# A change to a kernel

A Trainium2 kernel in raw Bass. Each change is traced through the code before it is run; then its result is given, and at the end why.

## The inputs

From the reference program:

~~~python
kernel_name = 'mk_gps_d4_gnn_r16_3df359'
~~~

The reference program's inputs, by name, type and shape:

~~~text
x: float32 [512, 768]
src: int32 [16384]
dst: int32 [16384]
L0_gnn_W1: float32 [768, 6144]
L0_gnn_a_src1: float32 [8, 768]
L0_gnn_a_dst1: float32 [8, 768]
L0_gnn_b1: float32 [6144]
L0_gnn_W2: float32 [6144, 768]
L0_gnn_a_src2: float32 [1, 768]
L0_gnn_a_dst2: float32 [1, 768]
L0_gnn_b2: float32 [768]
L0_mix_ln1_g: float32 [768]
L0_mix_ln1_b: float32 [768]
L0_mix_qkv_w: float32 [768, 2304]
L0_mix_qkv_b: float32 [2304]
L0_mix_w_orf: float32 [12, 64, 384]
L0_mix_proj_w: float32 [768, 768]
L0_mix_proj_b: float32 [768]
L0_mix_ln2_g: float32 [768]
L0_mix_ln2_b: float32 [768]
L0_mix_fc1_w: float32 [768, 3072]
L0_mix_fc1_b: float32 [3072]
L0_mix_fc2_w: float32 [3072, 768]
L0_mix_fc2_b: float32 [768]
L0_ffn_input_ids: int32 [1, 128]
L0_ffn_gate_w: float32 [768, 8]
L0_ffn_gate_bias: float32 [8]
L0_ffn_w1: float32 [8, 768, 192]
L0_ffn_w2: float32 [8, 192, 768]
L0_ffn_w3: float32 [8, 768, 192]
L0_ffn_w1s: float32 [768, 192]
L0_ffn_w2s: float32 [192, 768]
L0_ffn_w3s: float32 [768, 192]
L1_gnn_W1: float32 [768, 768]
L1_gnn_a_src1: float32 [8, 96]
L1_gnn_a_dst1: float32 [8, 96]
L1_gnn_b1: float32 [768]
L1_gnn_W2: float32 [768, 768]
L1_gnn_a_src2: float32 [1, 768]
L1_gnn_a_dst2: float32 [1, 768]
L1_gnn_b2: float32 [768]
L1_mix_ln_gamma: float32 [768]
L1_mix_ln_beta: float32 [768]
L1_mix_w_qkv: float32 [2304, 768]
L1_mix_w_proj: float32 [768, 768]
L1_mix_b_proj: float32 [768]
L1_ffn_fc1_w: float32 [192, 768]
L1_ffn_fc1_b: float32 [192]
L1_ffn_fc2_w: float32 [768, 192]
L1_ffn_fc2_b: float32 [768]
L1_ffn_gate_pair: float32 [6, 2, 768]
L1_ffn_atom_in_w: float32 [5, 192, 768]
L1_ffn_atom_in_b: float32 [5, 192]
L1_ffn_atom_out_w: float32 [5, 768, 192]
L1_ffn_atom_out_b: float32 [5, 768]
L1_ffn_balance_bias: float32 [6, 2]
L2_gnn_W: float32 [768, 768]
L2_gnn_b: float32 [768]
L2_mix_Wq: float32 [768, 768]
L2_mix_bq: float32 [768]
L2_mix_Wk: float32 [768, 768]
L2_mix_bk: float32 [768]
L2_mix_Wv: float32 [768, 768]
L2_mix_bv: float32 [768]
L2_mix_Wo: float32 [768, 768]
L2_mix_bo: float32 [768]
L2_ffn_shared_gate: float32 [768, 1536]
L2_ffn_shared_up: float32 [768, 1536]
L2_ffn_shared_down: float32 [1536, 768]
L2_ffn_routed_gate: float32 [3, 768, 1536]
L2_ffn_routed_up: float32 [3, 768, 1536]
L2_ffn_routed_down: float32 [3, 1536, 768]
L2_ffn_router_w: float32 [768, 3]
L2_ffn_routing_bias: float32 [3]
L3_gnn_W: float32 [768, 768]
L3_gnn_b: float32 [768]
L3_mix_qkv_w: float32 [768, 2304]
L3_mix_qkv_b: float32 [2304]
L3_mix_proj_w: float32 [768, 768]
L3_mix_proj_b: float32 [768]
L3_mix_fc1_w: float32 [768, 3072]
L3_mix_fc1_b: float32 [3072]
L3_mix_fc2_w: float32 [3072, 768]
L3_mix_fc2_b: float32 [768]
L3_mix_ln1_w: float32 [768]
L3_mix_ln1_b: float32 [768]
L3_mix_ln2_w: float32 [768]
L3_mix_ln2_b: float32 [768]
L3_ffn_router_w: float32 [768, 8]
L3_ffn_w1: float32 [8, 768, 192]
L3_ffn_b1: float32 [8, 192]
L3_ffn_w2: float32 [8, 192, 768]
L3_ffn_b2: float32 [8, 768]
~~~

## The kernel

This version passes the check below. Parts that the changes do not touch are left out, as marked.

~~~python
from contextlib import ExitStack, contextmanager
import concourse.bass as bass
import numpy as np
from concourse import mybir
F32 = mybir.dt.float32
F32R = mybir.dt.float32r
BF16 = mybir.dt.bfloat16
I32 = mybir.dt.int32
I16 = mybir.dt.int16
ALU = mybir.AluOpType
ACT = mybir.ActivationFunctionType
AX_X = mybir.AxisListType.X
P = 128
N = 512
D = 768
KC = D // P
NT = N // P
# ... lines 18 to 22 left out
GAT = 8
# ... lines 24 to 39 left out
COL = {}
# ... lines 41 to 49 left out
class Side:
# ... lines 51 to 53 left out
    def due(self, sem, k=1):
        n = self.seen[sem.name] = self.seen.get(sem.name, 0) + k
        return n if self.i is None else self.i * self.per.get(sem.name, 0) + n
    def coming(self, sem):
        n = self.seen.get(sem.name, 0) + 1
        return n if self.i is None else self.i * self.per.get(sem.name, 0) + n
    def step(self, ins):
        ins.then_inc(self.own, 1)
        self.eng.wait_ge(self.own, self.due(self.own))
    @contextmanager
    def loop(self, what, n):
        key = f"{what}/{self.name}"
        self.per = self.events.get(key, {})
        before, held = dict(self.seen), dict(self.pending)
# ... lines 68 to 120 left out
def build(nc, t, out, only=None, LOOP_EVENTS={}):
# ... lines 122 to 129 left out
    ctx = ExitStack()
    with ctx:
        def sb(name, shape, dt=F32, where=ctx):
            return where.enter_context(nc.sbuf_tensor(name, shape, dt))
        def sem(name):
            return ctx.enter_context(nc.semaphore(name))
        raw = sb("raw", [P, 2, 3, KC, P])
        w_hi = sb("w_hi", [P, 2, 3, KC, P], F32R)
        w_lo = sb("w_lo", [P, 2, 3, KC, P], F32R)
# ... lines 139 to 150 stand in the diff
        u_lo = sb("u_lo", [P, KC, 2 * GAT], F32R)
        ident_r = sb("ident_r", [P, P], F32R)
        row = sb("row", [P, N])
        rows = sb("rows", [P, 2, D])
# ... lines 155 to 159 left out
        counts = sb("counts", [P, NT, N], I16)
        no_edge = sb("no_edge", [P, NT, N], BF16)
        junk = sb("junk", [1, 16])
        ident = sb("ident", [P, P])
        ones = sb("ones", [P, P])
# ... lines 165 to 167 left out
        al = sb("al", [P, 2, NT, GAT])
        gat_v = sb("gat_v", [P, 4, NT, GAT])
        gat_r = sb("gat_r", [P, 2, NT, 8])
        gat_inv = sb("gat_inv", [P, 2, NT])
        with ExitStack() as s:
            e_hi = sb("e_hi", [P, NT, N], F32R, s)
            e_lo = sb("e_lo", [P, NT, N], F32R, s)
        with ExitStack() as s:
            edge_w = [sb(f"edge_w{u}", [P, NT, N], F32, s) for u in range(2)]
# ... lines 177 to 191 left out
        with ExitStack() as s:
            k_n = sb("k_n", [P, 2, NT, P], F32, s)
            v_n = sb("v_n", [P, 2, NT, P + 2], F32, s)
            q_t = sb("q_t", [P, 2, N], F32, s)
# ... lines 196 to 198 left out
        with ExitStack() as s:
            gate_s = sb("gate_s", [P, 12, NT, 8], F32, s)
            comb_n = sb("comb_n", [P, NT, 16], F32, s)
            with ExitStack() as s2:
                comb_t = sb("comb_t", [16, N], F32, s2)
                sel = sb("sel", [16, 3 * D], F32, s2)
                sel_now = sb("sel_now", [16, D], F32, s2)
            with ExitStack() as s2:
# ... lines 207 to 211 left out
        ps = ctx.enter_context(nc.psum_tensor("ps", [P, 8, N], F32))
        scr_n = scr[:, :, :].rearrange("p k n -> p (k n)").rearrange("p (m d) -> p m d", m=NT)
        hidden = exp_1[0]
# ... lines 215 to 231 stand in the diff
            n = W1_EARLY + slot + slot // 4
            return [m for m in ((n, n + 1) if slot % 4 == 3 else (n,)) if m < GAT * KC]
        def v_at(group, m):
            u = 4 * group + m
            v = w1_ring[:, :, :].rearrange("p a d -> p (a d)")[:, u * 396:u * 396 + 396] if u < 7 else scr[:, 2, 0:396]
            return v.rearrange("p (h c) -> p h c", h=6)
        head_n = [v[:, :, :].rearrange("p k n -> p (k n)")[:, 0:2 * GAT * C2].rearrange(
            "p (m h c) -> p m h c", m=2, h=GAT) for v in head_f]
        loaded, edges_in, rows_in, sel_in = (sem(n) for n in ("loaded", "edges_in", "rows_in", "sel_in"))
        orf_in = [sem(f"orf_in{b}") for b in range(2)]
        k2_made, q2_made = sem("k2_made"), sem("q2_made")
        setup_done = sem("setup_done")
        hot_made, hot_used = sem("hot_made"), sem("hot_used")
        pool_done = sem("pool_done")
        raw_in = [sem(f"raw_in{b}") for b in range(6)]
        w_high, w_split, w_used = sem("w_high"), sem("w_split"), sem("w_used")
        raw_used = sem("raw_used")
        tile_for = {"act": sem("tile_for_act"), "dve": sem("tile_for_dve")}
        bank_free = {r: [sem(f"bank_free_by_{r}{b}") for b in range(8)] for r in ("act", "dve")}
        act_to_dve, act_to_pe = sem("act_to_dve"), sem("act_to_pe")
        dve_to_act, dve_to_pe = sem("dve_to_act"), sem("dve_to_pe")
        rows_free, orf_free = sem("rows_free"), sem("orf_free")
        act_own, dve_own = sem("act_own"), sem("dve_own")
# ... lines 255 to 260 stand in the diff
        logits_out, row_terms, row_sets = sem("logits_out"), sem("row_terms"), sem("row_sets")
        exps_merged, inv_made = sem("exps_merged"), sem("inv_made")
# ... lines 263 to 265 left out
        def _(sp):
# ... lines 267 to 272 left out
            for n, (first, count, whole, before) in enumerate(stretches):
# ... lines 274 to 277 left out
                freed, freed_turns = raw_used if whole else w_split, before + count
                with sp.Fori(1, count) as i:
                    for b in range(6):
                        sp.wait_ge(freed, i * 6 + (before * 6 + b - 5))
                        load(i + first, b)
        @block.gpsimd
        def _(pool):
# ... lines 285 to 288 left out
            pool.iota(iota[:, :], pattern=[[1, N]], base=0, channel_multiplier=0).then_inc(setup_done, 1)
            pool.memset(ones[:, :], 1.0).then_inc(setup_done, 1)
# ... lines 291 to 309 left out
        def _(pe):
# ... lines 311 to 316 left out
            def done(mm, b, reader):
                mm.then_inc(tile_for[reader], 1)
                S.pending[b] = reader
# ... lines 320 to 426 left out
            def norm(since=None):
# ... lines 428 to 437 left out
                for j in range(KC):
                    pe.wait_ge(act_to_pe, S.due(act_to_pe))
# ... lines 440 to 448 left out
            def first_norm(e):
# ... lines 450 to 457 left out
                if e % 2 == 0 and 0 <= j < KC:
                    if j == 0:
                        use(7)
                    pe.wait_ge(act_to_pe, S.due(act_to_pe))
# ... lines 462 to 503 left out
            def x_to_nodes(units):
                for u in units:
                    half, w = divmod(u, KC)
# ... lines 507 to 709 left out
            def experts(X, what, n, per_chunk):
                def expert(first):
                    turn_t(X, "act", normed, last=False)
                    if first:
                        combine_rows()
                    pe.wait_ge(dve_to_pe, S.due(dve_to_pe))
                    if not per_chunk:
                        use(6)
                        done(pe.matmul(ps[:, 6], sel_now[:, 0:P], comb_t[:, :], start=True, stop=True), 6, "dve")
                    for g in range(2):
                        for j in range(3):
                            blocks()
                            f = 3 * g + j
                            tile_t(f, g, j, X, "dve")
                            if per_chunk:
                                use(6)
                                done(pe.matmul(ps[:, 6], sel_now[:, f * P:f * P + P], comb_t[:, :], start=True, stop=True),
                                     6, "dve")
                            blocks_used(1, False)
                    turn_t(H, "dve", chunks_due())
                expert(True)
                with S.loop(what, n - 1):
                    expert(False)
# ... lines 733 to 770 left out
            def gat_logits():
                pe.wait_ge(u_split, S.due(u_split))
                use(6)
                for k in range(KC):
                    pe.wait_ge(dve_to_pe, plain[k])
                    mm = mm3(ps[0:2 * GAT, 6], u_hi[:, k], u_lo[:, k], A[0][:, k], A[1][:, k], k == 0, k == KC - 1)
# ... lines 777 to 782 left out
            def gat_source(h):
# ... lines 784 to 787 left out
                done(pe.matmul(ps[:, b], gat_sel[0:16, h], row[0:16, :], start=True, stop=True), b, "dve")
            def gat_targets(half, b):
                pe.wait_ge(row_terms, half + 1)
                use(b)
                for m in range(NT):
                    mm = pe.transpose(ps[0:8, b, m * P:m * P + P], gat_r[:, half, m], ident[:, :])
                done(mm, b, "dve")
            def gat_head_rows(h):
                pe.wait_ge(row_sets, h // 4 + 1)
                for r in range(2):
                    b = (6 if h % 2 else 2) + r
                    use(b)
                    if owed[0]:
# ... lines 801 to 813 stand in the diff
                            mm = mm3(ps[:, b, 0:384].rearrange("p (j c) -> p j c", j=3), A[0][:, k, c], A[1][:, k, c],
                                     w_hi[:, g, :, k], w_lo[:, g, :, k], k == 0, k == KC - 1)
# ... lines 816 to 818 left out
            def gat_product(h):
                b = h % 2
                use(b)
                for k in range(NT):
                    pe.wait_ge(dve_to_pe, S.due(dve_to_pe))
                for m in range(NT):
                    for k in range(NT):
                        mm = pe.matmul(ps[:, b, m * P:m * P + C2], e_one[h % 4](k)[:, m * P:m * P + P],
                                       head_n[k // 2][:, k % 2, h], start=k == 0, stop=k == NT - 1, skip_group_check=True)
                done(mm, b, "dve")
                S.pending[b] = "act"
# ... lines 830 to 897 left out
            if part("mix1"):
                since = linear_attention(B, "attention1")
                gat_logits()
                def beside_projection(f, half=False):
                    if (f, half) == (4, True):
                        gat_source(4)
                        gat_source(5)
                    if (f, half) == (5, True):
                        gat_targets(0, 1)
                    if (f, half) == (5, False):
                        gat_source(6)
                        gat_source(7)
                        gat_head_rows(0)
# ... lines 911 to 917 left out
                        gat_source(3)
                turn_t(H, "dve", since, last=False, behind_chunk=behind_chunk, after=beside_projection,
# ... lines 920 to 935 stand in the diff
                acc_n = acc[:, :, :].rearrange("p k n -> p (k n)").rearrange("p (m d) -> p m d", m=NT)
                transposes(lambda m, j: acc_n[:, m, j * P:j * P + P], "act")
# ... lines 938 to 942 left out
            if part("ffn1"):
# ... lines 944 to 950 left out
                def class_gates():
                    pe.wait_ge(dve_to_pe, S.due(dve_to_pe))
                    for k in range(KC):
                        mm = pe.matmul(ps[:, 6, 0:30], ones[:, :], aux[:, k % 4, (k // 4) * 32:(k // 4) * 32 + 30],
# ... lines 955 to 984 left out
                for f in range(KC):
                    use(f)
                    for k in range(2):
                        if f == 0:
                            pe.wait_ge(act_to_pe, S.due(act_to_pe))
# ... lines 990 to 1039 left out
            if part("ffn3"):
# ... lines 1041 to 1060 left out
                for n in range(3):
                    for f in range(KC):
                        q = 6 * n + f
                        whole_block(turn + n, f)
                        if q < 16:
                            use(f)
                            c = slice(64 * (q // 2), 64 * (q // 2) + 64)
                            for k in range(KC):
                                if q == 0:
                                    pe.wait_ge(act_to_pe, S.due(act_to_pe))
# ... lines 1071 to 1076 left out
                for n in range(3):
                    if n == 0:
                        pe.wait_ge(act_to_pe, S.due(act_to_pe))
# ... lines 1080 to 1098 left out
                pe.wait_ge(act_to_pe, S.due(act_to_pe))
# ... lines 1100 to 1103 left out
        def _(act):
# ... lines 1105 to 1107 left out
            def freed(ins, b):
                ins.then_inc(bank_free["act"][b], 1)
                act.wait_ge(bank_free["act"][b], S.due(bank_free["act"][b]))
            def mark(sem):
                marks[0] = (marks[0] + 1) % 7
                act.activation(junk[:, marks[0]:marks[0] + 1], ones[0:1, 0:1], ACT.Copy).then_inc(sem, 1)
# ... lines 1114 to 1126 left out
            def norm(src, dst, X, beta=None):
                for j in range(KC):
# ... lines 1129 to 1131 left out
                    act.activation(aux[:, j % 4], scr[:, j], ACT.Square).then_inc(act_to_pe, 1)
                act.wait_ge(dve_to_act, S.due(dve_to_act))
                act.activation(row[:, :], row[:, :], ACT.Sqrt).then_inc(act_to_dve, 1)
                if X:
                    for j in range(KC):
                        act.wait_ge(dve_to_act, S.due(dve_to_act))
                        bias = {"bias": col(beta, j)} if beta else {}
                        act.activation(X[0][:, j], dst[:, j], ACT.Identity, **bias).then_inc(act_to_dve, 1)
            def norm_twice(beta):
                for j in range(KC):
# ... lines 1142 to 1144 left out
                    act.activation(aux[:, j % 4], scr[:, j], ACT.Square).then_inc(act_to_pe, 1)
# ... lines 1146 to 1149 left out
                for j in range(KC):
                    act.wait_ge(dve_to_act, S.due(dve_to_act))
                    act.activation(B[0][:, j], acc[:, j], ACT.Identity, bias=col(beta, j)).then_inc(act_to_dve, 1)
# ... lines 1153 to 1165 left out
            def edge_weights():
                act.wait_ge(tile_for["act"], S.due(tile_for["act"], 2))
                for m in range(NT):
# ... lines 1169 to 1172 left out
                    e2 = act.activation(aux[:, q + 1], ps[:, 3], ACT.Exp, bias=nv[:, 3, m:m + 1])
                    if m < NT - 1:
                        e2.then_inc(act_to_dve, 1)
                    else:
                        freed(e2, 3)
# ... lines 1178 to 1180 left out
            def head_output(bias, from_psum=False):
                for s in range(KC + 1):
                    if s < KC:
# ... lines 1184 to 1190 left out
                        act.activation(aux[:, q], src, ACT.Exp, bias=bias(s))
                        r = act.activation(aux[:, q + 1], src, ACT.Relu, bias=bias(s))
# ... lines 1193 to 1197 left out
                    if s >= 1:
                        act.wait_ge(dve_to_act, S.due(dve_to_act))
                        act.activation(H[0][:, s - 1], scr[:, s - 1], ACT.Identity, bias=-1.0).then_inc(act_to_dve, 1)
# ... lines 1201 to 1207 stand in the diff
            def next_w1(used):
                for n in used:
                    if n + W1_RING < GAT * KC:
                        act.wait_ge(w1_free, n + 2)
                        load_w1(n + W1_RING)
                    if n % KC == KC - 1 and n // KC + 2 < GAT:
                        act.wait_ge(w1_free, n + 2)
                        load_u_rows(n // KC + 2)
            def first_w1():
                act.wait_ge(w1_free, 1)
# ... lines 1218 to 1224 left out
            def gelu_turn(i, slots=True):
                for j in range(KC):
                    if j == 3 and not slots:
                        act.wait_ge(w1_free, GAT * KC + 1)
                        act.copy(u_hi[:, :, :], u_all[:, :, :]).then_inc(u_high, 1)
                    act.wait_ge(tile_for["act"], S.due(tile_for["act"]))
                    S.step(act.activation(ps[:, j], ps[:, j], ACT.Gelu_apprx_tanh, bias=col("L0_mix_fc1_b", i * KC + j)))
# ... lines 1232 to 1234 left out
                if slots:
                    for j in range(KC):
# ... lines 1237 to 1255 stand in the diff
                freed(e2, b + 1)
                act.wait_ge(bank_free["act"][b], S.due(bank_free["act"][b]))
                mark(act_to_dve)
            def gat_scaled(h):
                accn = acc[:, :, :].rearrange("p k n -> p (k n)").rearrange("p (m d) -> p m d", m=NT)
                act.wait_ge(inv_made, h + 1)
                for m in range(NT):
                    ins = act.activation(accn[:, m, h * C1:h * C1 + C1], ps[:, h % 2, m * P:m * P + C1], ACT.Identity,
                                         scale=gat_inv[:, h % 2, m:m + 1])
                freed(ins, h % 2)
# ... lines 1266 to 1268 left out
            def head_weights(h):
                act.wait_ge(tile_for["act"], S.due(tile_for["act"], 2))
                for m in range(NT):
                    q = 2 * (m % 2)
                    e1 = act.activation(aux[:, q], ps[:, 6], ACT.Exp, bias=al[:, 0, m, h:h + 1])
                    if m == NT - 1:
                        freed(e1, 6)
                    e2 = act.activation(aux[:, q + 1], ps[:, 7], ACT.Exp, bias=nv[:, 3, m:m + 1])
                    if m < NT - 1:
                        e2.then_inc(exps_made, 1)
# ... lines 1279 to 1287 left out
            def head_elu(h):
                for s in range(KC + 1):
                    if s < KC:
# ... lines 1291 to 1293 left out
                        act.activation(ps[:, s], ps[:, s], ACT.Relu, bias=b).then_inc(act_to_dve, 1)
                    if s >= 1:
                        act.wait_ge(dve_to_act, S.due(dve_to_act))
                        act.activation(H[0][:, s - 1], ps[:, s - 1], ACT.Identity, bias=-1.0).then_inc(act_to_dve, 1)
            def x_nodes():
                for u in range(2 * KC):
                    half, w = divmod(u, KC)
# ... lines 1301 to 1359 left out
            def experts(what, n):
                with S.loop(what, n) as i:
                    gated_high(KC)
# ... lines 1363 to 1368 left out
            def router_exp():
                act.wait_ge(dve_to_act, S.due(dve_to_act))
                act.activation(gate_s[:, 1], gate_s[:, 0], ACT.Exp).then_inc(act_to_dve, 1)
# ... lines 1372 to 1383 left out
            if "mix0" in parts:
# ... lines 1385 to 1397 left out
                for h in range(GAT):
                    head_elu(h)
                    if h + 1 < GAT:
                        aggregate_high()
                    if h + 2 < GAT:
# ... lines 1403 to 1409 left out
            if "ffn0" in parts:
                load_rows(ROW_L1)
# ... lines 1412 to 1417 stand in the diff
                S.step(act.activation(gate_s[:, 4], gate_s[:, 3], ACT.Ln))
                mark(act_to_dve)
# ... lines 1420 to 1428 stand in the diff
                gated_high(2)
            norm_twice("L1_mix_ln_beta")
            if "mix1" in parts:
                load_rows(ROW_KV1)
# ... lines 1433 to 1448 stand in the diff
                load_rows(ROW_L1B)
                act.wait_ge(dve_to_act, S.due(dve_to_act))
                features_n()
                edge_weights()
            if "ffn1" in parts:
# ... lines 1454 to 1461 left out
                act.activation(rt[:, 3, 0:6], rt[:, 2, 0:6], ACT.Exp).then_inc(act_to_dve, 1)
                act.activation(junk[:, 7:8], ones[0:1, 0:1], ACT.Gelu)
                for q in range(2):
                    act.wait_ge(tile_for["act"], S.due(tile_for["act"]))
                    freed(act.activation(scr[:, q], ps[:, q], ACT.Gelu, bias=col("L1_ffn_in_b", q)), q)
                    mark(act_to_pe)
# ... lines 1468 to 1480 left out
            if "ffn2" in parts:
                norm(x, acc, A)
                act.wait_ge(dve_to_act, S.due(dve_to_act))
                act.activation(gate_s[:, 2, :, 0:3], gate_s[:, 1, :, 0:3], ACT.Exp, scale=-1.0).then_inc(act_to_dve, 1)
# ... lines 1485 to 1496 left out
            if "ffn3" in parts:
# ... lines 1498 to 1507 left out
                act.activation(gate_s[:, 2], gate_s[:, 1], ACT.Exp).then_inc(act_to_dve, 1)
# ... lines 1509 to 1513 left out
                for q in range(16):
                    act.wait_ge(tile_for["act"], S.due(tile_for["act"]))
                    c, c0 = slice(q % 8 * 64, q % 8 * 64 + 64), 64 * (q // 2)
                    freed(act.activation(hidden[:, q // 8, c], ps[:, q % 6, c0:c0 + 64], ACT.Gelu_apprx_tanh,
                                         bias=col("L3_ffn_b1", q)), q % 6)
# ... lines 1519 to 1535 left out
        def _(dve):
# ... lines 1537 to 1540 left out
            def freed(ins, b):
                ins.then_inc(bank_free["dve"][b], 1)
                dve.wait_ge(bank_free["dve"][b], S.due(bank_free["dve"][b]))
            def mark(sem):
                marks[0] = (marks[0] + 1) % 7
                dve.memset(junk[:, 8 + marks[0]:9 + marks[0]], 0.0).then_inc(sem, 1)
# ... lines 1547 to 1549 left out
            def low(X, j, v, beta=None):
                dve.wait_ge(act_to_dve, S.due(act_to_dve))
                if beta:
                    dve.scalar_tensor_tensor(out=X[1][:, j], in0=v, scalar=col(beta, j), in1=X[0][:, j], op0=ALU.add,
                                             op1=ALU.subtract).then_inc(dve_to_pe, 1)
                    return
                dve.tensor_tensor(X[1][:, j], v, X[0][:, j], ALU.subtract).then_inc(dve_to_pe, 1)
# ... lines 1557 to 1676 left out
            def diagonals(v, block):
                dve.tensor_tensor(aux[:, :, block * P:block * P + P], ident[:, :].unsqueeze(1).to_broadcast([P, NT, P]),
                                  v.unsqueeze(2).to_broadcast([P, NT, P]), ALU.mult).then_inc(dve_to_pe, 1)
# ... lines 1680 to 1696 left out
            def edge_weights():
                def low_e(m):
                    dve.tensor_tensor(e_lo[:, m], scr[:, m], e_hi[:, m], ALU.subtract).then_inc(dve_to_pe, 1)
# ... lines 1700 to 1715 left out
            def head_output(from_psum=False):
                for s in range(KC + 2):
# ... lines 1718 to 1727 left out
                    if s >= 2:
                        j = s - 2
                        dve.wait_ge(act_to_dve, S.due(act_to_dve))
                        dve.scalar_tensor_tensor(out=H[1][:, j], in0=scr[:, j], scalar=-1.0, in1=H[0][:, j], op0=ALU.add,
                                                 op1=ALU.subtract).then_inc(dve_to_pe, 1)
            def attention_vectors(blocks):
                for n in blocks:
# ... lines 1735 to 1737 left out
                    dve.wait_ge(w1_in[n % W1_RING], (n // W1_RING + 1) * 16)
# ... lines 1739 to 1743 left out
                    ins.then_inc(w1_free, 1)
                    dve.wait_ge(w1_free, n + 2)
            def head_diag(v, block):
                dve.tensor_tensor(diag[:, :, block * P:block * P + P], ident[:, :].unsqueeze(1).to_broadcast([P, NT, P]),
                                  v.unsqueeze(2).to_broadcast([P, NT, P]), ALU.mult).then_inc(diag_made, 1)
# ... lines 1749 to 1766 left out
            def head_low(m):
                if m != NT - 2:
                    dve.wait_ge(exps_made, S.due(exps_made))
                dve.tensor_tensor(e_lo[:, m], scr[:, m], e_hi[:, m], ALU.subtract).then_inc(e_split, 1)
# ... lines 1771 to 1854 left out
            def performer():
# ... lines 1856 to 1885 left out
                def out_low(c):
                    dve.wait_ge(act_to_dve, S.due(act_to_dve))
                    dve.tensor_tensor(H[1][:, c], aux[:, 3], H[0][:, c], ALU.subtract).then_inc(dve_to_pe, 1)
# ... lines 1889 to 1918 left out
            def linear_attention(what, eps):
# ... lines 1920 to 1925 left out
                with S.loop(what, 3) as i:
# ... lines 1927 to 1958 left out
                    for g in range(2):
                        dve.wait_ge(act_to_dve, S.due(act_to_dve))
                        f = bass.ds(2 * i + g, 1)
                        dve.tensor_tensor(H[1][:, f].rearrange("p o n -> p (o n)"), aux[:, 2 + g],
                                          H[0][:, f].rearrange("p o n -> p (o n)"), ALU.subtract).then_inc(dve_to_pe, 1)
# ... lines 1964 to 1973 left out
            def experts(what, n, limit, per_chunk, beside=None):
                def expert(i):
                    dve.tensor_copy(sel_now[:, :], sel[:, bass.ds(i * D, D)]).then_inc(dve_to_pe, 1) if per_chunk else \
                        dve.tensor_copy(sel_now[:, 0:P], sel[:, bass.ds(i * P, P)]).then_inc(dve_to_pe, 1)
                    if not per_chunk:
                        dve.wait_ge(tile_for["dve"], S.due(tile_for["dve"]))
                        freed(dve.tensor_copy(row[:, :], ps[:, 6]), 6)
                    if beside:
                        beside(2 * i)
                    for j in range(KC):
                        if per_chunk:
                            clamped(j, j, limit)
                        else:
                            dve.wait_ge(tile_for["dve"], S.due(tile_for["dve"]))
                            freed(dve.tensor_tensor(scr[:, j], scr[:, j], ps[:, j], ALU.mult), j)
                            dve.tensor_tensor(scr[:, j], scr[:, j], row[:, :], ALU.mult).then_inc(dve_to_act, 1)
                        if j >= 1:
                            low(H, j - 1, scr[:, j - 1])
                    low(H, KC - 1, scr[:, KC - 1])
                    if beside:
                        beside(2 * i + 1)
                    add_t(x)
                if beside:
                    for i in range(n):
                        expert(i)
                else:
                    with S.loop(what, n) as i:
                        expert(i)
            def gat_vectors(blocks):
# ... lines 2003 to 2012 stand in the diff
                            S.step(ins)
                    ins.then_inc(w1_free, 1)
                    dve.wait_ge(w1_free, GAT_W1 + 2 + k)
                if KC - 1 in blocks:
                    mark(rows_free)
            most, total, top, src_02 = (gat_v[:, n] for n in range(4))
# ... lines 2019 to 2034 left out
            def gat_terms(half):
                c = slice(4 * half, 4 * half + 4)
# ... lines 2037 to 2039 left out
                dve.tensor_tensor(gat_r[:, half, :, 0:4], al[:, 1, :, c], top[:, :, c], ALU.subtract)
                S.step(dve.scalar_tensor_tensor(out=gat_r[:, half, :, 4:8], in0=al[:, 1, :, c], scalar=0.2, in1=top[:, :, c],
                                                op0=ALU.mult, op1=ALU.subtract))
# ... lines 2043 to 2056 stand in the diff
                        dve.wait_ge(exps_merged, S.due(exps_merged))
                        dve.scalar_tensor_tensor(out=e, in0=e, scalar=1.0, in1=counts[:, m - 1], op0=ALU.min, op1=ALU.mult)\
                           .then_inc(dve_to_pe, 1)
            def gat_inverse(h):
                inv = gat_inv[:, h % 2]
                dve.wait_ge(tile_for["dve"], S.due(tile_for["dve"]))
                S.step(dve.tensor_scalar(inv, ps[:, h % 2, :].rearrange("p (m c) -> p m c", m=NT)[:, :, C1], 1e-16, None, ALU.add))
                dve.reciprocal(inv, inv).then_inc(inv_made, 1)
# ... lines 2065 to 2071 left out
            def best(src, eq, mask):
                S.step(dve.tensor_reduce(nv[:, 8], src, AX_X, ALU.max))
                S.step(dve.tensor_tensor(eq, src, nv[:, 8, :].unsqueeze(2).to_broadcast(list(src.shape)), ALU.is_equal))
                S.step(dve.scalar_tensor_tensor(out=eq, in0=eq, scalar=-100.0, in1=gate_s[:, 11, :, 0:src.shape[2]],
                                                op0=ALU.mult, op1=ALU.add))
                S.step(dve.tensor_reduce(nv[:, 8], eq, AX_X, ALU.min))
                S.step(dve.tensor_tensor(mask, eq,
                                         nv[:, 8, :].unsqueeze(2).to_broadcast(list(src.shape)), ALU.is_equal))
            def numbers():
                for e in range(8):
                    dve.memset(gate_s[:, 11, :, e:e + 1], float(e))
# ... lines 2083 to 2086 left out
            def router_logits(n):
                dve.wait_ge(tile_for["dve"], S.due(tile_for["dve"]))
                freed(dve.tensor_copy(row[0:n, :], ps[0:n, 6]), 6)
# ... lines 2090 to 2096 stand in the diff
                best(rank, tmp, mask)
                S.step(dve.tensor_tensor(two, two, mask, ALU.add))
                S.step(dve.tensor_tensor(two, two, score, ALU.mult))
                S.step(dve.tensor_reduce(nv[:, 9], two, AX_X, ALU.add))
                S.step(dve.tensor_scalar(nv[:, 9], nv[:, 9], 1e-6 if n == 8 else 0.0, None, ALU.max))
# ... lines 2102 to 2107 stand in the diff
            dve.wait_ge(edges_in, 32)
            dve.wait_ge(setup_done, n_setup)
# ... lines 2110 to 2126 left out
            if "mix0" in parts:
# ... lines 2128 to 2145 left out
                dve.tensor_tensor(u_lo[:, :, :], u_all[:, :, :], u_hi[:, :, :], ALU.subtract).then_inc(u_split, 1)
# ... lines 2147 to 2166 left out
                for h in range(GAT):
# ... lines 2168 to 2174 left out
                    for u in range(2 * NT):
# ... lines 2176 to 2180 left out
                        if h + 1 == GAT and u >= NT:
# ... lines 2182 to 2185 left out
                for m in range(NT):
                    dve.wait_ge(act_to_dve, S.due(act_to_dve))
                    dve.tensor_tensor(bn[1][:, m], accn[:, m], bn[0][:, m], ALU.subtract)
# ... lines 2189 to 2191 left out
            if "ffn0" in parts:
# ... lines 2193 to 2195 left out
                S.step(dve.tensor_scalar(gate_s[:, 1], gate_s[:, 0], -1.0, None, ALU.mult))
                dve.tensor_tensor(gate_s[:, 1], gate_s[:, 1], gate_s[:, 0], ALU.max).then_inc(dve_to_act, 1)
                dve.wait_ge(act_to_dve, S.due(act_to_dve))
                dve.tensor_scalar(gate_s[:, 3], gate_s[:, 2], 1.0, None, ALU.add).then_inc(dve_to_act, 1)
                dve.wait_ge(act_to_dve, S.due(act_to_dve))
                dve.scalar_tensor_tensor(out=gate_s[:, 5], in0=gate_s[:, 0], scalar=0.0, in1=gate_s[:, 4], op0=ALU.max,
                                         op1=ALU.add).then_inc(dve_to_act, 1)
                dve.wait_ge(act_to_dve, S.due(act_to_dve))
# ... lines 2204 to 2215 stand in the diff
                for j in range(2):
                    low(H, j, scr[:, j])
# ... lines 2218 to 2237 left out
            if "gnn1" in parts:
                gat_maxima(6)
                gat_maxima(7)
                gat_terms(1)
# ... lines 2242 to 2250 stand in the diff
                features_n(lambda m: terms(sn, m))
                source_row()
# ... lines 2253 to 2258 left out
            if "ffn1" in parts:
                norm(x, acc, None, 1e-5)
                g3 = small[:, :, GP:GP + 12]
                for k in range(KC):
                    o = aux[:, k % 4, (k // 4) * 32:(k // 4) * 32 + 30]
                    xk = acc[:, k, 0:NCLS]
                    dve.tensor_tensor(o[:, 0:12].rearrange("p (n r) -> p n r", r=2), g3[:, k].rearrange("p (n r) -> p n r", r=2),
                                      xk.unsqueeze(2).to_broadcast([P, NCLS, 2]), ALU.mult)
# ... lines 2267 to 2301 left out
                bias = COL["L1_ffn_in_b"] + 2
# ... lines 2303 to 2411 left out
def weight_stream(v, parts):
# ... lines 2413 to 2438 left out
    if "gnn0" in parts:
        w1, w2 = v["L0_gnn_W1"], v["L0_gnn_W2"]
# ... lines 2441 to 2509 left out
def lay_out(v, parts):
# ... lines 2511 to 2517 left out
    rows = np.zeros((NROWS, 2, D), np.float32)
    rows[0:8, 0], rows[0:8, 1] = v["L0_gnn_a_src1"], v["L0_gnn_a_dst1"]
    rows[ROW_L0B, 0], rows[ROW_L0B, 1] = v["L0_gnn_a_src2"][0], v["L0_gnn_a_dst2"][0]
    rows[ROW_L1, 0], rows[ROW_L1, 1] = v["L1_gnn_a_src1"].reshape(D), v["L1_gnn_a_dst1"].reshape(D)
    rows[ROW_L1B, 0], rows[ROW_L1B, 1] = v["L1_gnn_a_src2"][0], v["L1_gnn_a_dst2"][0]
    rows[ROW_KV0] = v["L0_mix_qkv_b"].reshape(3, D)[1:]
    rows[ROW_KV2, 0], rows[ROW_KV2, 1] = v["L2_mix_bk"], v["L2_mix_bv"]
    rows[ROW_KV3] = v["L3_mix_qkv_b"].reshape(3, D)[1:]
# ... lines 2526 to 2560 left out
~~~

## The check

Each version is built for the chip and then run in the instruction-level simulator with its race detector on. The run must end, and the outputs must be finite and agree with the reference within bounds. A version can fail by a data race, a semaphore race, a deadlock, NaN or inf, wrong values, a read of memory that it has not written, or a refusal by the build. The simulator fills memory that was never written with NaN and refuses most reads of bytes that still belong to an earlier tile.

## Change 1, to the kernel above

~~~diff
--- before.py
+++ after.py
@@ -139,12 +139,16 @@
         x = sb("x", [P, KC, N])
         acc = sb("acc", [P, KC, N])
         scr = sb("scr", [P, KC, N])
+        with ExitStack() as s:
+            aux_r = sb("aux_r", [P, 4, N], F32R, s)
         aux = sb("aux", [P, 4, N])
         with ExitStack() as s:
             A, B, H = ((sb(f"{n}_hi", [P, KC, N], F32R, s), sb(f"{n}_lo", [P, KC, N], F32R, s)) for n in "ABH")
         exp_02, head_f, exp_1 = ((sb(f"{n}_0", [P, KC, N]), sb(f"{n}_1", [P, KC, N])) for n in ("exp_02", "head_f", "exp_1"))
         with ExitStack() as s:
             x_n = sb("x_n", [P, NT, D], F32R, s)
+        with ExitStack() as s:
+            ring_r = sb("ring_r", [P, 4, D], F32R, s)
         w1_ring = sb("w1_ring", [P, 4, D])
         u_all = sb("u_all", [P, KC, 2 * GAT])
         u_hi = sb("u_hi", [P, KC, 2 * GAT], F32R)
@@ -215,17 +219,19 @@
         counts_f = exp_02[0]
         spread = w1_ring[:, :, :].rearrange("p a d -> p (a d)")[:, 0:NT * N].rearrange("p (m n) -> p m n", m=NT)
         elu_exp = exp_02[1]
+        gat_sel_r = ring_r[:, :, :].rearrange("p a d -> p (a d)")[:, NT * N:NT * N + GAT * P].rearrange("p (h c) -> p h c", h=GAT)
+        gat_set = aux_r[0:8, :, :]
         gat_sel = w1_ring[:, :, :].rearrange("p a d -> p (a d)")[:, NT * N:NT * N + GAT * P].rearrange("p (h c) -> p h c", h=GAT)
         e_one = [lambda m: edge_w[0][:, m], lambda m: exp_1[0][:, m], lambda m: exp_1[1][:, m], lambda m: spread[:, m]]
-        e_slope = [lambda m: edge_w[1][:, m], lambda m: exp_1[m // 2][:, 4 + m % 2], lambda m: exp_02[0][:, m],
-                   lambda m: exp_02[1][:, m]]
-        slope_of = [0, 1, 0, 1, 2, 3, 0, 1]
+        e_slope = [lambda m: edge_w[1][:, m], lambda m: exp_1[m // 2][:, 4 + m % 2]]
         GAT_W1 = GAT * KC
         x_n_lo = A[0][:, :, :].rearrange("p k n -> p (k n)").rearrange("p (m d) -> p m d", m=NT)
         diag = scr[:, 4:6].rearrange("p a n -> p (a n)").rearrange("p (m c) -> p m c", m=NT)
         def w1_slot(n):
             return w1_ring[:, n] if n < 4 else w1_last[:, :]
         W1_RING, W1_EARLY = 5, 4
+        def gat_w1(k):
+            return w1_ring[:, k] if k < 4 else head_f[k - 4][:, :, :].rearrange("p k n -> p (k n)")[:, 0:D]
         def w1_loads(slot):
             return len([n for n in range(GAT_W1) if n % W1_RING == slot])
         def w1_blocks_at(slot):
@@ -255,6 +261,7 @@
         stored = sem("stored")
         w1_in = [sem(f"w1_in{b}") for b in range(W1_RING)]
         u_rows_in = [sem(f"u_rows_in{b}") for b in range(2)]
+        gat_w1_in = [sem(f"gat_w1_in{b}") for b in range(2)]
         w1_free, u_high, u_split = sem("w1_free"), sem("u_high"), sem("u_split")
         nodes_made, diag_made = sem("nodes_made"), sem("diag_made")
         exps_made, e_raw, e_split = sem("exps_made"), sem("e_raw"), sem("e_split")
@@ -801,13 +808,14 @@
                         pe.matmul(ps[0:2, b, 0:2], ones_b[:, :], ones_b[:, :], start=True, stop=True,
                                   skip_group_check=True).then_inc(w_used, owed[0])
                         owed[0] = 0
-                    done(pe.matmul(ps[:, b], gat_sel[0:8, 4 * r + h % 4], aux[0:8, 2 + h // 4], start=True, stop=True), b, "act")
+                    pe.matmul(ps[:, b], gat_sel_r[0:8, 4 * r + h % 4], gat_set[:, 2 + h // 4], start=True, stop=False)
+                    done(pe.matmul(ps[:, b], gat_sel_r[0:8, 4 * r + h % 4], gat_set[:, h // 4], start=False, stop=True), b, "act")
             def gat_features(between):
                 for g in range(2):
                     blocks(3)
                     for m in range(NT):
                         t = 4 * g + m
-                        b = (0, 1, 4, 5)[t % 4]
+                        b = (0, 1, 4, 5, 4, 5, 4, 5)[t]
                         use(b)
                         c = slice(m * P, m * P + P)
                         for k in range(KC):
@@ -920,16 +928,21 @@
                        halfway=lambda f: beside_projection(f, True))
             if part("gnn1"):
                 def beside_features(t):
-                    if t == 1:
+                    if t == 0:
                         gat_targets(1, 4)
-                    if t in (1, 2):
-                        gat_head_rows(t)
+                    if t in (0, 1, 3):
+                        gat_head_rows((1, 2, None, 3)[t])
+                    if t == 5:
+                        pe.wait_ge(act_to_pe, S.due(act_to_pe))
+                    if t in (5, 6):
+                        gat_product(t - 5)
+                        gat_head_rows(t - 1)
                 gat_features(beside_features)
-                gat_head_rows(3)
-                pe.wait_ge(act_to_pe, S.due(act_to_pe))
-                for h in range(GAT):
+                for h in range(2, GAT):
+                    if h == 4:
+                        pe.wait_ge(act_to_pe, S.due(act_to_pe))
                     gat_product(h)
-                    if h + 4 < GAT:
+                    if h < 4:
                         gat_head_rows(h + 4)
                 unpend()
                 pe.wait_ge(act_to_pe, S.due(act_to_pe))
@@ -1201,7 +1214,8 @@
             def load_w1(n):
                 act.dma_start(w1_slot(n % W1_RING), t["w1"][n]).then_inc(w1_in[n % W1_RING], 16)
             def load_gat_w1(k):
-                act.dma_start(w1_ring[:, k % 4], t["w1"][GAT_W1 + k]).then_inc(w1_in[k % 4], 16)
+                act.dma_start(gat_w1(k), t["w1"][GAT_W1 + k])\
+                   .then_inc(w1_in[k] if k < 4 else gat_w1_in[k - 4], 16)
             def load_u_rows(h):
                 act.dma_start(u_rows[:, h % 2], t["rows"][bass.ds(h, 1)].rearrange("o a d -> (o a) d").partition_broadcast(P))\
                    .then_inc(u_rows_in[h % 2], 16)
@@ -1237,19 +1251,18 @@
                         next_w1(used_at(12 * i + KC + j - 1))
             def gat_feature(u):
                 g, m = divmod(u, NT)
-                b = (0, 1, 4, 5)[u % 4]
+                b = (0, 1, 4, 5, 4, 5, 4, 5)[u]
                 act.wait_ge(tile_for["act"], S.due(tile_for["act"]))
                 freed(act.copy(head_n[m // 2][:, m % 2, 4 * g:4 * g + 4, 0:C1],
                                ps[:, b, 0:384].rearrange("p (h c) -> p h c", h=4)), b)
             def gat_exps(h):
                 b = 6 if h % 2 else 2
-                before = [u for u in range(h) if slope_of[u] == slope_of[h]]
-                if before:
-                    act.wait_ge(exps_merged, NT * (before[-1] + 1))
+                if h >= 2:
+                    act.wait_ge(exps_merged, NT * (h - 1))
                 act.wait_ge(tile_for["act"], S.due(tile_for["act"], 2))
                 for m in range(NT):
                     e1 = act.activation(e_one[h % 4](m), ps[:, b], ACT.Exp, bias=al[:, 0, m, h:h + 1])
-                    e2 = act.activation(e_slope[slope_of[h]](m), ps[:, b + 1], ACT.Exp, bias=gat_v[:, 3, m, h:h + 1])
+                    e2 = act.activation(e_slope[h % 2](m), ps[:, b + 1], ACT.Exp, bias=gat_v[:, 3, m, h:h + 1])
                     if m < NT - 1:
                         e2.then_inc(act_to_dve, 1)
                 e1.then_inc(bank_free["act"][b], 1)
@@ -1412,6 +1425,8 @@
                 for k in range(4):
                     load_gat_w1(k)
                 norm(x, acc, A)
+                for k in range(4, KC):
+                    load_gat_w1(k)
                 act.wait_ge(dve_to_act, S.due(dve_to_act))
                 act.activation(gate_s[:, 2], gate_s[:, 1], ACT.Exp, scale=-1.0).then_inc(act_to_dve, 1)
                 act.wait_ge(dve_to_act, S.due(dve_to_act))
@@ -1420,9 +1435,6 @@
                 act.wait_ge(dve_to_act, S.due(dve_to_act))
                 act.activation(gate_s[:, 6], gate_s[:, 5], ACT.Sqrt).then_inc(act_to_dve, 1)
                 act.dma_start(sel[0:16, :], t["sel0"]).then_inc(sel_in, 16)
-                for k in range(4, KC):
-                    act.wait_ge(w1_free, GAT_W1 + k - 2)
-                    load_gat_w1(k)
                 experts("experts0", 2)
                 act.wait_ge(w1_free, GAT_W1 + 1 + KC)
                 act.copy(u_hi[:, :, :], u_all[:, :, :]).then_inc(u_high, 1)
@@ -1433,16 +1445,26 @@
                 linear_attention("attention1", "zero")
             if "gnn1" in parts:
                 gat_exps(0)
-                for u in range(2 * NT):
-                    gat_feature(u)
-                    if u in (1, 2):
-                        gat_exps(u)
+                gat_feature(0)
+                gat_exps(1)
+                gat_feature(1)
+                gat_exps(2)
+                gat_feature(2)
+                gat_feature(3)
                 mark(act_to_pe)
                 gat_exps(3)
-                for h in range(4, GAT):
-                    gat_exps(h)
-                    gat_scaled(h - 4)
-                for h in range(GAT - 4, GAT):
+                gat_feature(4)
+                gat_feature(5)
+                gat_exps(4)
+                gat_feature(6)
+                gat_scaled(0)
+                gat_exps(5)
+                gat_feature(7)
+                mark(act_to_pe)
+                for h in range(1, 3):
+                    gat_scaled(h)
+                    gat_exps(h + 5)
+                for h in range(3, GAT):
                     gat_scaled(h)
                 mark(act_to_pe)
                 head_output(lambda j: col("L1_gnn_b1", j), True)
@@ -2003,10 +2025,10 @@
                 for k in blocks:
                     if k == 0:
                         dve.wait_ge(rows_in, S.due(rows_in, 16))
-                    dve.wait_ge(w1_in[k % 4], (w1_loads(k % 4) + k // 4 + 1) * 16)
+                    dve.wait_ge(w1_in[k] if k < 4 else gat_w1_in[k - 4], (w1_loads(k) + 1) * 16 if k < 4 else 16)
                     for r in range(2):
                         product = flat[:, r * D:r * D + D]
-                        S.step(dve.tensor_tensor(product, w1_ring[:, k % 4], rows[:, r], ALU.mult))
+                        S.step(dve.tensor_tensor(product, gat_w1(k), rows[:, r], ALU.mult))
                         ins = dve.tensor_reduce(u_all[:, k, r * GAT:r * GAT + GAT], product.rearrange("p (h c) -> p h c", h=GAT),
                                                 AX_X, ALU.add)
                         if r == 0:
@@ -2043,14 +2065,15 @@
                 mark(row_terms)
             def gat_targets(half, b):
                 dve.wait_ge(tile_for["dve"], S.due(tile_for["dve"]))
-                freed(dve.tensor_copy(aux[0:8, 2 + half], ps[0:8, b]), b)
+                S.step(dve.tensor_copy(gat_set[:, 2 + half], ps[0:8, b]))
+                freed(dve.tensor_tensor(gat_set[:, half], ps[0:8, b], gat_set[:, 2 + half], ALU.subtract), b)
                 mark(row_sets)
             def gat_weights(h):
                 for m in range(NT + 1):
                     if m < NT:
                         e = e_one[h % 4](m)
                         dve.wait_ge(act_to_dve, S.due(act_to_dve))
-                        dve.scalar_tensor_tensor(out=e, in0=e, scalar=1.0, in1=e_slope[slope_of[h]](m), op0=ALU.min, op1=ALU.max)\
+                        dve.scalar_tensor_tensor(out=e, in0=e, scalar=1.0, in1=e_slope[h % 2](m), op0=ALU.min, op1=ALU.max)\
                            .then_inc(exps_merged, 1)
                     if m >= 1:
                         e = e_one[h % 4](m - 1)
@@ -2090,7 +2113,7 @@
                 mark(dve_to_pe)
                 dve.wait_ge(tile_for["dve"], S.due(tile_for["dve"]))
                 freed(dve.tensor_copy(gate_s[:, 0, :, 0:n], ps[:, 7, 0:32].rearrange("p (m e) -> p m e", m=NT)[:, :, 0:n]), 7)
-            def combine(n, score, rank):
+            def combine(n, score, rank, beside=None):
                 mask, two, tmp = gate_s[:, 7, :, 0:n], gate_s[:, 8, :, 0:n], gate_s[:, 9, :, 0:n]
                 best(rank, tmp, two)
                 S.step(dve.scalar_tensor_tensor(out=rank, in0=two, scalar=-3e38, in1=rank, op0=ALU.mult, op1=ALU.add))
@@ -2102,6 +2125,8 @@
                 S.step(dve.reciprocal(nv[:, 9], nv[:, 9]))
                 dve.tensor_tensor(comb_n[:, :, 0:n], two, nv[:, 9, :].unsqueeze(2).to_broadcast([P, NT, n]), ALU.mult)\
                    .then_inc(dve_to_pe, 1)
+                if beside:
+                    beside()
                 dve.wait_ge(tile_for["dve"], S.due(tile_for["dve"]))
                 freed(dve.tensor_copy(comb_t[:, :], ps[0:16, 6]), 6)
                 dve.wait_ge(sel_in, S.due(sel_in, 16))
@@ -2204,12 +2229,12 @@
                 for m in range(NT):
                     ins = dve.tensor_tensor(gate_s[:, 10, m], gate_s[:, 6, m], vecs[:, V_GATE:V_GATE + 8], ALU.add)
                 S.step(ins)
-                combine(8, gate_s[:, 6], gate_s[:, 10])
-                experts("experts0", 2, 10.0, True, lambda n: gat_vectors((range(4), range(4, KC))[n]) if n < 2 else None)
+                combine(8, gate_s[:, 6], gate_s[:, 10], lambda: gat_vectors(range(3)))
+                experts("experts0", 2, 10.0, True, lambda n: gat_vectors(range(3, KC)) if n == 1 else None)
                 dve.tensor_copy(sel_now[:, 0:2 * P], sel[:, 2 * D:2 * D + 2 * P]).then_inc(dve_to_pe, 1)
                 dve.wait_ge(u_high, S.due(u_high))
                 dve.tensor_tensor(u_lo[:, :, :], u_all[:, :, :], u_hi[:, :, :], ALU.subtract).then_inc(u_split, 1)
-                S.step(dve.tensor_tensor(gat_sel[0:16], ones[0:16, :].unsqueeze(1).to_broadcast([16, GAT, P]),
+                S.step(dve.tensor_tensor(gat_sel_r[0:16], ones[0:16, :].unsqueeze(1).to_broadcast([16, GAT, P]),
                                          ident[0:16, 0:GAT].unsqueeze(2).to_broadcast([16, GAT, P]), ALU.mult))
                 for j in range(2):
                     clamped(j, j, 10.0)
@@ -2242,9 +2267,9 @@
                 gat_targets(1, 4)
                 for h in range(GAT):
                     gat_weights(h)
-                    if h >= 2:
-                        gat_inverse(h - 2)
-                for h in range(GAT - 2, GAT):
+                    if h >= 3:
+                        gat_inverse(h - 3)
+                for h in range(GAT - 3, GAT):
                     gat_inverse(h)
                 head_output(True)
                 mark(dve_to_act)
~~~

### Trace

1. Hunks in order.
- `aux_r` and `ring_r` (F32R) are opened and released just before `aux` and `w1_ring`, so each aliases the same bytes under another name.
- New views `gat_sel_r` (on `ring_r`) and `gat_set = aux_r[0:8]`. `e_slope` is cut to two buffers. `gat_w1(k)` puts blocks 4 and 5 in `head_f[0]` and `head_f[1]`.
- New semaphores `gat_w1_in`.
- PE `gat_head_rows`: two accumulating F32R matmuls. Feature banks become (0,1,4,5,4,5,4,5).
- PE `gnn1`: products 0 and 1 move inside the feature loop, and there is a second `act_to_pe` wait.
- ACT: `load_gat_w1` target and semaphore, bank tuple, `exps_merged` wait, loads 4 and 5 moved up behind `norm(x, acc, A)`, new `gnn1` order.
- DVE: `gat_vectors` waits, `gat_targets` writes a high and a low part, `combine(beside)`, `gat_sel_r` write, `gat_inverse` lags by 3.

2. Space and operands. The aliases are released before the real tensors are allocated, so SBUF does not grow. Two semaphores are added.
- The matmul takes `gat_sel_r[0:8, ..]` as [8,128] and `gat_set[:, n]` as [8,512]. Both are F32R and start at partition 0, and the output is one bank.
- The DVE subtract has one PSUM input and one SBUF input, which is legal.
- `gat_sel_r` is written by DVE under its own name in `ffn0`. `gat_set[:, 2+half]` and `gat_set[:, half]` are written under their own name before `mark(row_sets)`.

3. The other reader of the selector. `gat_source` is unchanged: `pe.matmul(ps[:, b], gat_sel[0:16, h], row[0:16, :], ...)`.
- It reads through `w1_ring` at elements 2048 to 3071, which is the end of slot 2 (1536 to 2303) and slot 3.
- Before the change DVE wrote `gat_sel[0:16]` under `w1_ring`. Now the only write goes to `gat_sel_r[0:16]`, under `ring_r`.
- The last writer of those bytes before `gat_source` is therefore `ring_r`, and the read is made as `w1_ring`.
- Does any line rewrite the bytes as `w1_ring` in between? `load_gat_w1(2)` and `load_gat_w1(3)` come before the selector write. `spread` covers only elements 0 to 2047. No printed line writes `gat_sel` any more.
- The check refuses most reads of bytes that belong to another tile, and this read meets that rule at the first `gat_source` in `mix1`. The values themselves, 0 and 1, would be right.
- Lines 784 to 787 of `gat_source` are left out. They run on PE, which has no SBUF write port, so they cannot supply the write.

4. `aux_r` slots 0 and 1 are new territory for `gat_targets`.
- Half 0 runs during the projection of `mix1`, and half 1 in `gnn1`. Slot 2 was already taken at the same point.
- The visible reader in `linear_attention` is `aux[:, 2 + g]`, on DVE and earlier.
- Later, ACT `head_output` writes `aux[:, q]` before it reads. It follows `gat_exps(7)`, which waits on `tile_for["act"]` for the last `gat_head_rows` matmul. That wait orders the overwrite.
- Other users of `aux[:, 0:2]` in `mix1` are left out.

5. Moved loads 4 and 5. `head_f` is declared after the A, B, H scope closes, in the order `exp_02`, `head_f`, `exp_1`. So `exp_02` aliases A, `head_f` aliases B and `exp_1` aliases H.
- The DMA writes B's bytes after ACT's `norm(x, acc, A)`, and the `w1_free` wait is gone.
- Are B's readers finished? In `norm`, ACT waits on `dve_to_act`, which follows DVE's earlier work and PE's sum matmuls, so earlier B use is plausibly covered. The last B users of `gnn0` are left out.
- The next B write is in `norm_twice`, after `act.wait_ge(w1_free, GAT_W1 + 1 + KC)`. That value is 55, reached once block 5 has been read, so this side is ordered.
- DVE reads `gat_w1(k)` under `head_f`, the name the DMA wrote.

6. `gat_vectors` counts.
- For k<4 the wait is `(w1_loads(k)+1)*16`, the same as before because k//4 was 0. For k=4 and 5 each semaphore gets one DMA and the wait is 16.
- `w1_free` still gets six increments in the order 0 to 5, with waits 50 to 55.
- Blocks 0 to 2 now run inside `combine`, after the `comb_n` increment. Block 3 onward runs at `beside(1)`.
- The definition of `flat` is left out, so a clash at the new position cannot be tested.

7. Order in `gnn1`.
- PE: F0, T1 (bank 4), R1, F1, R2, F2, F3, R3, F4, F5, wait, P0, R4, F6, P1, R5, F7, P2, R6, P3, R7, wait, P4 to P7. R0 comes earlier, in `mix1`.
- ACT: E0, F0, E1, F1, E2, F2, F3, mark, E3, F4, F5, E4, F6, S0, E5, F7, mark, S1, E6, S2, E7, S3 to S7.
- The `tile_for["act"]` order on PE is R0, F0, R1, F1, R2, F2, F3, R3, F4, F5, R4, F6, R5, F7, R6, R7. ACT consumes them in the same order.
- `act_to_pe` has three marks and three waits. P0 to P3 need features 0 to 3, covered by the first mark. P4 onward needs 4 to 7, covered by the second.

8. Is there a cycle?
- DVE runs terms(1), T1, W0, W1, W2, W3, I0, W4, I1, W5, I2, W6, I3, W7, I4 to I7.
- E2 waits for `exps_merged` ≥ 4 (W0), which follows DVE T1, which needs PE T1 after F0. `row_terms` 2 comes from DVE without any ACT `gnn1` work visible.
- S0 needs I0, which needs W3, E3 and P0. All come earlier.
- P2 needs bank 0 freed by S0. E5 needs R5, which follows P1 and needs W1. S1 needs I1, after W4 and E4.
- P3 needs S1, and E6 needs R6, which follows P2. S2 needs I2, after W5. E7 needs R7, after P3. P4 needs S2 and W4.
- No cycle appears.

9. Buffer reuse.
- `e_slope[h%2]` is last read by W(h−2). The wait `NT*(h-1)` is 4 for h=2 and 24 for h=7, which counts all four merges of head h−2.
- `e_one[h%4]` is rewritten by E4 after R4, which PE issues after P0. The Trainium skill, TensorE: Matmul & The Clock Gate, states that matmuls complete in program order. The same holds for R5/P1, R6/P2 and R7/P3.
- `gat_inv[:, 0]` is rewritten by I2 after P2, whose `use(0)` waits for S0's `freed`.
- Banks 0 and 1 carry no features after t=1, so the products own them. Dropping `exp_02` from `e_slope` removes writes onto A while the features still read it.

10. Weighing. The reordered schedule, the counts and the buffer reuse close. The early DMA into B's bytes and the early `gat_vectors` rest partly on lines left out, and are only possible faults. The read in step 3 happens on every schedule: `gat_source` reads `w1_ring` bytes last written as `ring_r`, in `mix1`, before any of the new `gnn1` order. The forecast is that the simulator refuses that read.

Verdict before the run: it reads memory that it has not written, or goes out of bounds (chance of passing: 17 in 100).

### Result

The version read memory that it had not written, or went out of bounds.

~~~text
RuntimeError: Attempt to read data for sbuf tensor w1_ring (id: 28) accessed memory that's potentially conflicting with
  - ring_r (line 133, 
~~~

## Trying a fix

Step 3 of the trace found this fault. The message names w1_ring as the tensor read and ring_r as the conflicting one, and is cut after line 133. A repair can give gat_source an F32 selector that ring_r does not own; a broadcast of ident needs no storage.

~~~diff
--- before.py
+++ after.py
@@ -222,5 +222,5 @@
         gat_sel_r = ring_r[:, :, :].rearrange("p a d -> p (a d)")[:, NT * N:NT * N + GAT * P].rearrange("p (h c) -> p h c", h=GAT)
         gat_set = aux_r[0:8, :, :]
-        gat_sel = w1_ring[:, :, :].rearrange("p a d -> p (a d)")[:, NT * N:NT * N + GAT * P].rearrange("p (h c) -> p h c", h=GAT)
+        gat_sel = ident[0:16, 0:GAT].unsqueeze(2).to_broadcast([16, GAT, P])
         e_one = [lambda m: edge_w[0][:, m], lambda m: exp_1[0][:, m], lambda m: exp_1[1][:, m], lambda m: spread[:, m]]
         e_slope = [lambda m: edge_w[1][:, m], lambda m: exp_1[m // 2][:, 4 + m % 2]]
~~~

Block h of the new view is column h of ident repeated 128 times, exactly the values that DVE wrote before, and the F32 pairing with row stays. No write, count or space is added, and gat_head_rows keeps its F32R selector. The risks are a refusal of a zero-step stationary operand and a later fault so far hidden, in aux under aux_r or in the new gnn1 order. On balance a pass is somewhat more likely than not. Chance of passing: 62 in 100.

The patched version passed the check.

The run confirms the cause and that a zero-step stationary operand is accepted by the build and the simulator; the patched version was not run on a chip. The patch cures the fault: `gat_source` no longer reads bytes that `ring_r` owns. It adds no wait and gives up no part of the change. Another place to mend was `gat_head_rows`, with a broadcast column of `ident_r` as selector and the DVE write put back on `w1_ring`; the lines that write `ident_r` are left out.

## Why change 1 failed

The deciding rule comes from the check: most reads are refused while the bytes belong to another tensor. Before the change, DVE wrote under `gat_sel`, a view of the tensor that the matmul read.

Likely only the checker objects. The selector's bytes and the write's position are unchanged, and the values are 0 and 1. On a chip: not run.

The trace in hindsight. Step 3 decided it. The range 2048 to 3071, the wait of 55, the waits 50 to 55 and the merge counts 4 and 24 recount correctly.

Step 3 did not test `v_at`, another view of `w1_ring` reaching element 2771, whose uses are left out. Steps 4, 5 and 6 rested partly on left-out lines: other users of `aux[:, 0:2]`, the last users of B, and `flat`. The patched version keeps `aux_r`, the early loads into `head_f` and the early `gat_vectors`, so those doubts and the reordered `gnn1` schedule are settled for the simulator check only.

To carry over. When a write is moved to another tensor over the same SBUF bytes, list every reader of the old view, including those outside the diff. This check refuses most reads of another tensor's bytes, so each should read under the name that last wrote the bytes, or take its values from a tensor that the alias does not overlap.
